# A change to a kernel

A Trainium2 kernel in Tile for eight cores. Each change is traced through the code before it is run; then its result is given, and at the end why.

## The inputs

From the reference program:

~~~python
kernel_name = 'mk_macaron_d1_jaxref_r8_6e2d94'
~~~

The reference program's inputs, by name, type and shape, before any split over the cores:

~~~text
L0_attn_x: bfloat16 [1, 2048, 128]
L0_attn_norm1_w: bfloat16 [128]
L0_attn_norm1_b: bfloat16 [128]
L0_attn_norm2_w: bfloat16 [128]
L0_attn_norm2_b: bfloat16 [128]
L0_attn_wq: bfloat16 [128, 128]
L0_attn_wk: bfloat16 [128, 128]
L0_attn_wv: bfloat16 [128, 128]
L0_attn_wo: bfloat16 [128, 128]
L0_attn_w1: bfloat16 [512, 128]
L0_attn_b1: bfloat16 [512]
L0_attn_w2: bfloat16 [128, 512]
L0_attn_b2: bfloat16 [128]
L0_attn_ls1: bfloat16 [128]
L0_attn_ls2: bfloat16 [128]
L0_ffn_Wr: bfloat16 [128, 8]
L0_ffn_Wu: bfloat16 [7, 128, 512]
L0_ffn_Wg: bfloat16 [7, 128, 512]
L0_ffn_Wd: bfloat16 [7, 512, 128]
L0_ffn_Wu_s: bfloat16 [128, 512]
L0_ffn_Wg_s: bfloat16 [128, 512]
L0_ffn_Wd_s: bfloat16 [512, 128]
~~~

## The kernel

This version passes the check below. Parts that the changes do not touch are left out, as marked.

~~~python
import numpy as np
import concourse.bass as bass
import concourse.tile as tile
from concourse import mybir
from concourse.kernels.custom_comms.mesh import tile_mesh_allgather_device
F = mybir.dt.float32
B = mybir.dt.bfloat16
H = mybir.dt.float16
I32 = mybir.dt.int32
ACT = mybir.ActivationFunctionType
OP = mybir.AluOpType
AX = mybir.AxisListType
EPS = 1e-5
WINDOW = 125
CAP = 64
NS = 7 * CAP
RT8 = float(np.sqrt(8.0))
def input_shard_spec():
    return {"L0_attn_x": (None, ("core_a", "core_b", "hbm"), None)}
def _consts():
    import ml_dtypes
    i = np.arange(128)
# ... lines 23 to 25 left out
    for e in range(128):
        j = e % 8
        if j < 4:
            rm[e + 4, e] = -1.0
        else:
            rm[e - 4, e] = 1.0
    own = ((i[None, :] - i[:, None] >= 0) & (i[None, :] - i[:, None] < WINDOW)).astype(np.float64)
    prev = ((i[None, :] + 128 - i[:, None]) < WINDOW).astype(np.float64)
    hd = i // 8
    before = (hd // 4) * 4 + (hd % 4 + 3) % 4
# ... lines 36 to 46 left out
    for c in range(8):
        t = np.arange(256) + c * 256
        f = t[None, :] * inv[i % 4][:, None]
        fh = (t[None, 0:128] - 128) * inv[i % 4][:, None]
        tabh[c] = np.concatenate([np.cos(fh), np.sin(fh)], 1)
        tab[c, :, 0:256] = np.cos(f)
        tab[c, :, 256:512] = np.sin(f)
        tab[c, :, 512:640] = prev * (1.0 if c > 0 else 0.0)
        tab[c, :, 640:642] = 1.0 if c > 0 else 0.0
    return c1, c2, cf, tab.astype(np.float16), tabh.astype(np.float16)
class K:
    pass
def rsqrt(k, out, v, eps):
    k.nc.vector.tensor_scalar(out, v, eps, None, OP.add)
    k.nc.gpsimd.tensor_tensor(out, out, k.mhalf[:, 0:out.shape[1]], OP.pow)
def early_stats(k, src):
    nc = k.nc
    nc.vector.bn_stats(k.st[:, 1, :], src[:, 1, :])
    nc.vector.bn_aggr(k.mv[:, 1, :], k.st[:, 1, :])
    rsqrt(k, k.r[:, 1:2], k.mv[:, 1, 1:2], EPS)
class Warm:
    def __init__(self, k):
        self.k, self.t = k, k.pp.tile([128, 512], F, name="warm", tag="a")
    def __call__(self, n):
        for _ in range(n):
            self.k.nc.tensor.matmul(self.t[:, 0:128], lhsT=self.k.ones[:], rhs=self.k.ones[:], start=True, stop=True)
class Acc:
    def __init__(self, nc):
        self.nc, self.start = nc, True
    def __call__(self, out, lhsT, rhs, stop=False):
        self.nc.tensor.matmul(out, lhsT=lhsT, rhs=rhs, start=self.start, stop=stop, skip_group_check=True)
        self.start = False
def moe(k, src, last, hooks, warm):
    nc, tc, wp, pp, dp = k.nc, k.tc, k.wp, k.pp, k.dp
    sfx = "_m2" if last else "_m1"
    def hook(n):
        if n in hooks:
            hooks[n]()
    st, mv, r = k.st, k.mv, k.r
    z = dp.tile([128, 2, 128], B, name="z" + sfx)
    m = dp.tile([128, 2], F, name="m" + sfx)
    mb = m[:].unsqueeze(2).broadcast_to([128, 2, 8])
    oh = dp.tile([128, 2, 8], B, name="oh" + sfx)
    def stats(b):
        nc.vector.bn_stats(st[:, b, :], src[:, b, :])
        nc.vector.bn_aggr(mv[:, b, :], st[:, b, :])
    def onehot():
        nc.vector.reduce_max(m[:], L[:], axis=AX.X)
        nc.vector.tensor_tensor(oh[:], L[:], mb, OP.is_ge)
    def zb(b):
        nc.vector.tensor_scalar(z[:, b, :], src[:, b, :], mv[:, b, 0:1], r[:, b:b + 1], OP.subtract, OP.mult)
        nc.tensor.transpose(zp[:, b * 128:(b + 1) * 128], z[:, b, :], k.ident)
    zp = pp.tile([128, 256], B, name="zp", tag="b")
    R = pp.tile([128, 2, 8], F, name="R", tag="b")
    nc.tensor.matmul(R[:], lhsT=k.ones[0:1, :], rhs=k.base[0:1, 0:2, :], start=True, stop=False)
    if last:
        L = k.L
        onehot()
        k.late_x2()
        nc.vector.bn_stats(st[:, 0, :], src[:, 0, :])
    else:
        tp = pp.tile([128, 256], B, name="tpb", tag="b")
        xT = dp.tile([128, 256], B, name="xTb")
        for b in range(2):
            nc.tensor.transpose(tp[:, b * 128:(b + 1) * 128], src[:, b, :], k.ident)
        warm(4)
        stats(0)
        stats(1)
        rsqrt(k, r[:], mv[:, :, 1], EPS)
        hook("router")
        nc.vector.tensor_copy(xT[:], tp[:])
        L = pp.tile([128, 2, 8], F, name="L", tag="b")
        for b in range(2):
            nc.tensor.matmul(L[:, b, :], lhsT=xT[:, b * 128:(b + 1) * 128], rhs=k.Wr_hi[:], start=True, stop=False)
            nc.tensor.matmul(L[:, b, :], lhsT=xT[:, b * 128:(b + 1) * 128], rhs=k.Wr_lo[:], start=False, stop=True)
        warm(3)
        onehot()
    nc.tensor.matmul(R[:], lhsT=k.ustrict, rhs=oh[:], start=False, stop=False)
    nc.tensor.matmul(R[:, 1, :], lhsT=k.ones[:], rhs=oh[:, 0, :], start=False, stop=True)
    warm(11 if last else 3)
    sl = dp.tile([128, 2, 8], F, name="sl" + sfx)
    slot = dp.tile([128, 2], F, name="slot" + sfx)
    ta = dp.tile([128, 2, 8], F, name="ta" + sfx)
    tb = dp.tile([128, 2, 8], F, name="tb" + sfx)
    P = dp.tile([128, 2, NS], B, name="P" + sfx)
    slot_h = dp.tile([128, 2], H, name="sloth" + sfx)
    zT = dp.tile([128, 256], B, name="zT" + sfx)
    srow = pp.tile([128, 256], F, name="srow", tag="b")
    xg = [pp.tile([128, w], F, name="xg", tag="b") for w in (4 * CAP, 3 * CAP)]
    xs = dp.tile([128, NS], B, name="xs" + sfx)
    def pm(lo, hi):
        for b in range(2):
            nc.vector.tensor_scalar(P[:, b, lo:hi], k.iota_h[:, lo:hi], slot[:, b:b + 1], None, OP.is_equal)
    def gather(i):
        lo, hi = ((0, 4 * CAP), (4 * CAP, NS))[i]
        for b in range(2):
            nc.tensor.matmul(xg[i][:], lhsT=z[:, b, :], rhs=P[:, b, lo:hi], start=(b == 0), stop=(b == 1))
    if last:
        nc.vector.tensor_tensor(sl[:], oh[:], R[:], OP.mult)
        nc.vector.bn_aggr(mv[:, 0, :], st[:, 0, :])
        nc.vector.tensor_reduce(slot[:], sl[:], axis=AX.X, op=OP.add)
        rsqrt(k, r[:, 0:1], mv[:, 0, 1:2], EPS)
        nc.vector.tensor_tensor(ta[:], mb, L[:], OP.subtract)
        zb(1)
        warm(4)
        pm(0, 4 * CAP)
        zb(0)
    else:
        zb(0)
        nc.vector.tensor_tensor(sl[:], oh[:], R[:], OP.mult)
        zb(1)
        warm(4)
        nc.vector.tensor_reduce(slot[:], sl[:], axis=AX.X, op=OP.add)
        nc.vector.tensor_tensor(ta[:], mb, L[:], OP.subtract)
        pm(0, 4 * CAP)
    nc.scalar.copy(zT[:], zp[:])
    gather(0)
    pm(4 * CAP, NS)
    gather(1)
    nc.vector.tensor_copy(slot_h[:], slot[:])
    nc.gpsimd.tensor_tensor(ta[:], ta[:], r[:].unsqueeze(2).broadcast_to([128, 2, 8]), OP.mult)
    nc.scalar.copy(xs[:, 0:4 * CAP], xg[0][:])
    nc.scalar.activation(tb[:], ta[:], ACT.Tanh, scale=0.5)
    nc.vector.tensor_copy(xs[:, 4 * CAP:], xg[1][:])
    hs = dp.tile([128, 4, 256], B, name="hs" + sfx)
    tiles = {}
    def shA(cc):
        ag, au = tiles["s", cc] = [pp.tile([128, 512], F, name="a", tag="a") for _ in range(2)]
        for a, W in ((ag, k.Wg_s), (au, k.Wu_s)):
            for c in range(2):
                nc.tensor.matmul(a[:, c * 256:(c + 1) * 256], lhsT=W[:, 2 * cc + c::4], rhs=zT[:], start=True, stop=True)
    def shS(cc):
        ag, au = tiles["s", cc]
        s = dp.tile([128, 512], B, name="s" + sfx, tag="s", bufs=3)
        nc.scalar.activation(s[:], ag[:], ACT.Silu)
        nc.vector.scalar_tensor_tensor(hs[:, 2 * cc:2 * cc + 2, :].rearrange("p c t -> p (c t)"), s[:], 0.5, au[:], OP.mult, OP.mult)
    shA(0)
    nc.gpsimd.tensor_scalar(ta[:], tb[:], 1.0, None, OP.add)
    nc.gpsimd.tensor_scalar(tb[:], tb[:], -1.0, 1.0, OP.mult, OP.add)
    nc.vector.reciprocal(ta[:], ta[:])
    nc.gpsimd.tensor_tensor(ta[:], ta[:], tb[:], OP.mult)
    shS(0)
    shA(1)
    for b in range(2):
        nc.tensor.matmul(srow[:, b * 128:(b + 1) * 128], lhsT=slot_h[:, b:b + 1].broadcast_to([128, 128]), rhs=k.ident, start=True, stop=True)
    p = dp.tile([128, 2], F, name="p" + sfx)
    nc.vector.tensor_reduce(p[:], ta[:], axis=AX.X, op=OP.add)
    ph = dp.tile([128, 2], H, name="ph" + sfx)
# ... lines 195 to 197 left out
    srow_h = dp.tile([128, 256], H, name="srowh" + sfx)
    nc.scalar.copy(srow_h[:], srow[:])
    PT = dp.tile([128, 4, 256], B, name="PT" + sfx)
    tok = (lambda b: slice(b, None, 2)) if last else (lambda b: slice(b * 128, (b + 1) * 128))
    y = dp.tile([128, 4, 128], B, name="y" + sfx)
    ps = dp.tile([128, 4], F, name="psl" + sfx)
    pq = pp.tile([128, 4], F, name="pq", tag="b")
    yp = pp.tile([128, 4, 128], F, name="yp", tag="b")
    acc = pp.tile([128, 2, 128], F, name="acc", tag="b")
    add = Acc(nc)
    hts = {}
    NE = (2, 2, 2, 1)
    if last:
        k.oh2 = oh
    else:
        k.oh1 = oh
    def eA(g):
        ag, au = tiles["e", g] = [pp.tile([128, 512], F, name="a", tag="a") for _ in range(2)]
        for a, W in ((ag, k.Wg), (au, k.Wu)):
            for i in range(NE[g]):
                e = 2 * g + i
                for c in range(4):
                    o = (i * 4 + c) * CAP
                    nc.tensor.matmul(a[:, o:o + CAP], lhsT=W[:, e, c::4], rhs=xs[:, e * CAP:(e + 1) * CAP], start=True, stop=True)
    def eS(g):
        (ag, au), w = tiles["e", g], NE[g] * CAP
        s = dp.tile([128, 512], B, name="s" + sfx, tag="s", bufs=3)
        nc.scalar.activation(s[:, 0:4 * w], ag[:, 0:4 * w], ACT.Silu)
        h = hts[g] = dp.tile([128, 512], B, name="h" + sfx, tag="h", bufs=3)
        nc.vector.tensor_tensor(h[:, 0:4 * w], s[:, 0:4 * w], au[:, 0:4 * w], OP.mult)
    def eD(g):
        for i in range(NE[g]):
            for c in range(4):
                o = (i * 4 + c) * CAP
                nc.tensor.matmul(yp[i * CAP:(i + 1) * CAP, g, :], lhsT=hts[g][:, o:o + CAP], rhs=k.Wd[:, 2 * g + i, c, :], start=(c == 0), stop=(c == 3))
    def eY(g):
        w = NE[g] * CAP
        nc.scalar.activation(y[0:w, g, :], yp[0:w, g, :], ACT.Copy, scale=ps[0:w, g:g + 1])
    def eC(g):
        w = NE[g] * CAP
        for b in range(2):
            add(acc[:, b, :], PT[0:w, g, tok(b)], y[0:w, g, :], stop=(g == 3))
    def ePT(g):
        w = NE[g] * CAP
        eng = nc.gpsimd if g else nc.vector
        eng.tensor_scalar(PT[0:w, g, :], srow_h[0:w, :], float(g * 128), k.iota_p[0:w, 0:1], OP.subtract, OP.is_equal)
    eA(0)
    for gg in range(4):
# ... lines 246 to 261 left out
    eY(0)
    if last:
        for b in range(2):
            for q in range(2):
                add(acc[64 * q:64 * q + 64, b, :], k.ident_f[:, b::2], src[:, q, :])
        eA(3)
        eD(1)
# ... lines 269 to 271 left out
        flags(k)
    else:
        add(acc[:], k.ident, src[:])
        hook("prep")
        eD(1)
# ... lines 277 to 286 left out
    eC(3)
    return acc
def flags(k):
    nc, dp = k.nc, k.dp
    cnt = k.pp.tile([128, 48], F, name="cnt", tag="b")
    nc.tensor.matmul(cnt[:], lhsT=k.ones[0:1, :], rhs=k.lim[:], start=True, stop=False)
    for i, oh in enumerate((k.oh1, k.oh2)):
        for b in range(2):
            nc.tensor.matmul(cnt[:, 8 * i:8 * i + 8], lhsT=k.ones[:], rhs=oh[:, b, :], start=False, stop=False)
    nc.tensor.matmul(cnt[:, 16:48], lhsT=k.ones[:], rhs=k.bad, start=False, stop=True)
    fl = dp.tile([128, 2], F, name="fl")
    flb = dp.tile([128, 2], B, name="flb")
    nc.vector.tensor_reduce(fl[:, 0:1], cnt[:, 0:16], axis=AX.X, op=OP.add)
    nc.vector.reduce_max(fl[:, 1:2], cnt[:], axis=AX.X)
    nc.vector.tensor_scalar(flb[:], fl[:, 0:1].broadcast_to([128, 2]), float(512 - 2 * (7 * CAP + 4096)), fl[:, 1:2], OP.subtract, OP.max)
    tile_mesh_allgather_device(k.tc, k.flx[:], flb[:], "R p f -> S p R f", replica_groups=[list(range(8))])
def attention(k, x1, hooks):
    nc, tc, wp, pp, dp = k.nc, k.tc, k.wp, k.pp, k.dp
    warm = Warm(k)
    st = dp.tile([128, 2, 6], F, name="sta")
    mv = dp.tile([128, 2, 2], F, name="mva")
    for b in range(2):
        nc.vector.bn_stats(st[:, b, :], x1[:, b, :])
    for b in range(2):
        nc.vector.bn_aggr(mv[:, b, :], st[:, b, :])
    r1 = dp.tile([128, 2], F, name="r1")
    r12 = dp.tile([128, 2], F, name="r12")
    rsqrt(k, r12[:], mv[:, :, 1], EPS * EPS / (1.0 + EPS))
    rsqrt(k, r1[:], mv[:, :, 1], EPS)
    x1s = dp.tile([128, 2, 128], F, name="x1s")
    nc.vector.tensor_copy(x1s[:], x1[:])
    hooks["weights"]()
    hooks["ffn_w1"]()
    warm(2)
    zh = dp.tile([128, 2, 128], B, name="zh")
    zhp = pp.tile([128, 256], B, name="zhp", tag="b")
    hT = dp.tile([128, 256], B, name="hT")
    for b in range(2):
        nc.vector.tensor_scalar(zh[:, b, :], x1[:, b, :], mv[:, b, 0:1], r12[:, b:b + 1], OP.subtract, OP.mult)
        nc.tensor.transpose(zhp[:, b * 128:(b + 1) * 128], zh[:, b, :], k.ident)
    hooks["ffn_w2"]()
    nc.vector.tensor_scalar(hT[:], zhp[:], k.vec[:, 0:1], k.vec[:, 1:2], OP.mult, OP.add)
    zr = dp.tile([128, 2, 128], F, name="zr")
    raw = pp.tile([128, 2, 256], F, name="raw", tag="b")
    rot = pp.tile([128, 2, 256], F, name="rot", tag="b")
# ... lines 332 to 334 left out
    vp = pp.tile([128, 2, 128], F, name="vp", tag="b")
# ... lines 336 to 338 left out
    sq = dp.tile([128, 2, 256], B, name="sq")
    trot = dp.tile([128, 2, 256], B, name="trot")
    traw = dp.tile([128, 2, 256], B, name="traw")
    kqr = dp.tile([128, 2, 256], B, name="kqr")
    kr, qr = kqr[:, 0, :], kqr[:, 1, :]
    kmx = dp.tile([128, 2], F, name="kmx")
    kq = dp.tile([128, 2], F, name="kq")
# ... lines 346 to 349 left out
    nc.vector.tensor_copy(k.hflag[:], k.tab[:, 640:641])
    nc.gpsimd.tensor_scalar(k.qmaskh[:], k.qmask, k.hflag[:, 0:1], None, OP.mult)
    knqn = pp.tile([128, 2, 2, 128], F, name="knqn", tag="b")
    kn, qn = knqn[:, 0], knqn[:, 1]
    nc.tensor.matmul(knqn[:], lhsT=k.bdrot, rhs=sq[:], start=True, stop=True)
    nc.scalar.copy(hx[:, 128:256], vp[:, 1, :])
    warm(8)
    nc.vector.tensor_tensor(traw[:], raw[:], cos, OP.mult)
    nc.vector.reduce_max(kmx[:], kn, axis=AX.X)
# ... lines 359 to 361 left out
    km = dp.tile([128, 4, 3, 128], B, name="km")
    va = dp.tile([128, 3, 16, 9], B, name="va")
    nc.gpsimd.memset(va[:, :, :, 8:9], 1.0)
    qm = dp.tile([128, 2, 2, 128], B, name="qm")
    bnd = dp.tile([128, 2, 128], F, name="bnd")
    def shift_a(qb):
        nc.scalar.activation(bnd[:, qb, :], qn[:, qb, :], ACT.Ln, scale=kq[:, qb:qb + 1], bias=k.tiny[:, 0:1])
        nc.scalar.activation(bnd[:, qb, :], bnd[:, qb, :], ACT.Exp, scale=0.5)
    def shift_b(qb, q, eng):
        eng.tensor_scalar(qm[:, qb, q, :], qr[:, qb * 128:qb * 128 + 128], (k.meven, k.modd)[q], (k.codd, k.ceven)[q], OP.mult, OP.add)
    def shift_c(qb):
        for q, mk in ((0, k.nodd), (1, k.neven)):
            nc.vector.scalar_tensor_tensor(qm[:, qb, q, :], bnd[:, qb, :], mk, qm[:, qb, q, :], OP.mult, OP.add)
    kr2 = kr.rearrange("p (b t) -> p b t", b=2)
    def qmk(j):
        j = j % 4
        return k.qmask[:, j:j + 1]
    shift_a(1)
    shift_b(1, 0, nc.gpsimd)
    shift_b(1, 1, nc.vector)
    nc.vector.tensor_scalar(km[:, 0, 1:3, :], kr2, qmk(0), qmk(1), OP.mult, OP.add)
# ... lines 383 to 385 left out
    shift_c(1)
    nc.gpsimd.tensor_copy(hx[:, 256:257], kmx[:, 1:2])
    nc.gpsimd.tensor_copy(hx[:, 0:128], kr[:, 128:256])
    nc.vector.tensor_copy(va[:, 1:3, :, 0:8], vp[:].rearrange("p b (h d) -> p b h d", d=8))
    with tc.collective(replica_groups=[list(range(8))], shared_outs=[k.every[:]], sems=1) as cc:
        (recv,) = cc.sems
        cc.remote_dma_broadcast_einops(k.every[:], hx[:], remote_sem=recv, repeat="R p f -> S p R f")
        for q in range(2):
            shift_b(0, q, nc.gpsimd)
        cc.wait_inc(recv, 16, acquire=[k.every[:]])
    halo = lambda a, b: k.every[:, bass.ds(k.hslot, 1), a:b].rearrange("p a f -> p (a f)")
    nc.gpsimd.tensor_scalar(kq[:, 0:1], halo(256, 257), k.hflag[:, 0:1], kmx[:, 0:1], OP.mult, OP.max)
    for j in range(4):
        nc.gpsimd.tensor_scalar(km[:, j, 0, :], halo(0, 128), k.qmaskh[:, j:j + 1], qmk(j + 1), OP.mult, OP.add)
    nc.gpsimd.tensor_copy(va[:, 0, :, 0:8], halo(128, 256).rearrange("p (h d) -> p h d", d=8))
    for b in (1, 0):
        nc.gpsimd.tensor_scalar(zr[:, b, :], x1s[:, b, :], mv[:, b, 0:1], r1[:, b:b + 1], OP.subtract, OP.mult)
    for b in (1, 0):
        nc.gpsimd.tensor_tensor(x1s[:, b, :], x1s[:, b, :], k.b2bc[:], OP.add)
    xb = dp.tile([128, 2, 128], F, name="xb")
    h2T = dp.tile([128, 2, 128], B, name="h2T")
    chunks = [(qb, kb, g) for qb, kb in ((1, 1), (1, 2), (0, 1), (0, 0)) for g in range(4)]
    sc, Pt, ops, opa = {}, {}, {}, {}
    def cS(c):
        for i in range(2):
            sc[c + i] = pp.tile([128, 512], F, name="s", tag="a")
        for j in range(4):
            for i in range(2):
                qb, kb, g = chunks[c + i]
                nc.tensor.matmul(sc[c + i][:, j * 128:(j + 1) * 128], lhsT=km[32 * g:32 * g + 32, j, kb, :],
                                 rhs=qm[32 * g:32 * g + 32, qb, j % 2, :], start=True, stop=True)
    def cE(c):
        P = Pt[c] = dp.tile([128, 4, 128], B, name="Pa", tag="Pa", bufs=8)
        nc.scalar.activation(P[:].rearrange("p h q -> p (h q)"), sc[c][:], ACT.Exp, scale=1.0 / RT8)
    def cM(c):
        qb, kb, g = chunks[c]
        mask = k.own if kb == qb + 1 else (k.tab[:, 512:640] if qb == 0 else k.prev)
        nc.vector.tensor_tensor(Pt[c][:], Pt[c][:], mask.unsqueeze(1).broadcast_to([128, 4, 128]), OP.mult)
    def cV(c):
        qb, kb, g = chunks[c]
        if qb not in ops:
            ops[qb] = pp.tile([128, 16, 9], F, name="op", tag="b")
            opa[qb] = Acc(nc)
        for h in range(4):
            opa[qb](ops[qb][:, g * 4 + h, :], Pt[c][:, h, :], va[:, kb, g * 4 + h, :], stop=(c % 8 >= 4))
    rd = dp.tile([128, 2, 16], F, name="rd")
    bad = dp.tile([128, 2, 16], B, name="bad")
    k.bad = bad[:].rearrange("p a b -> p (a b)")
    o = dp.tile([128, 2, 128], B, name="o")
    oT = dp.tile([128, 2, 128], B, name="oT")
    st2 = dp.tile([128, 2, 6], F, name="st2")
    mv2 = dp.tile([128, 2, 2], F, name="mv2")
    rb = dp.tile([128, 2], F, name="rb")
    zb = dp.tile([128, 2, 128], B, name="zb")
    fps, fos = {}, {}
    xbT = dp.tile([128, 2, 128], F, name="xbT")
    def t1(qb):
        op = ops[qb]
        nc.vector.reciprocal(rd[:, qb, :], op[:, :, 8])
        nc.gpsimd.tensor_scalar(bad[:, qb, :], rd[:, qb, :], 1e30, None, OP.is_gt)
        nc.vector.tensor_tensor(o[:, qb, :].rearrange("p (h d) -> p h d", d=8), op[:, :, 0:8], rd[:, qb, :].unsqueeze(2).broadcast_to([128, 16, 8]), OP.mult)
    aos = {}
    def t2a(qb):
        ao = aos[qb] = pp.tile([128, 128], F, name="ao", tag="b")
        nc.tensor.matmul(ao[:], lhsT=k.ident_f[:], rhs=zr[:, qb, :], start=True, stop=False)
    def t2(qb):
        oTp = pp.tile([128, 128], B, name="oTp", tag="b")
        nc.tensor.transpose(oTp[:], o[:, qb, :], k.ident)
        nc.vector.tensor_copy(oT[:, qb, :], oTp[:])
        nc.tensor.matmul(aos[qb][:], lhsT=oT[:, qb, :], rhs=k.woT[:], start=False, stop=True)
    def t3(qb):
        ao = aos[qb]
        nc.vector.bn_stats(st2[:, qb, :], ao[:])
        nc.vector.bn_aggr(mv2[:, qb, :], st2[:, qb, :])
        rsqrt(k, rb[:, qb:qb + 1], mv2[:, qb, 1:2], EPS)
        nc.vector.tensor_tensor(xb[:, qb, :], x1s[:, qb, :], ao[:], OP.add)
    def t4(qb):
        nc.vector.tensor_scalar(zb[:, qb, :], aos[qb][:], mv2[:, qb, 0:1], rb[:, qb:qb + 1], OP.subtract, OP.mult)
        zbp = pp.tile([128, 128], B, name="zbp", tag="b")
        nc.tensor.transpose(zbp[:], zb[:, qb, :], k.ident)
        return zbp
    def t4b(qb):
        fp = fps[qb] = pp.tile([128, 4, 128], F, name="fp", tag="a")
        fadd = fps[qb, 0] = Acc(nc)
        for c in range(4):
            fadd(fp[:, c, :], k.b1row[0:1, c::4], k.ones[0:1, :])
    def t5(qb, zbp):
        nc.vector.tensor_scalar(h2T[:, qb, :], zbp[:], k.vec[:, 2:3], k.vec[:, 3:4], OP.mult, OP.add)
        for c in range(4):
            fps[qb, 0](fps[qb][:, c, :], k.w1T[:, c, :], h2T[:, qb, :], stop=True)
    def t6a(qb):
        xbp = pp.tile([128, 128], F, name="xbp", tag="b")
        nc.tensor.transpose(xbp[:], xb[:, qb, :], k.ident_f[:])
        return xbp
    def t6b(qb, xbp):
        nc.vector.tensor_copy(xbT[:, qb, :], xbp[:])
    def t6(qb):
        t6b(qb, t6a(qb))
    cS(0)
    cS(2)
    def step(c):
        if c == 3:
            hooks["router2"]()
        elif c == 9:
            t1(1)
            t2a(1)
        elif c == 12:
            t2(1)
        elif c == 14:
            t2a(0)
    for c in range(16):
        cE(c)
        if c == 3:
            nc.scalar.activation(bnd[:, 0, :], qn[:, 0, :], ACT.Ln, scale=kq[:, 0:1], bias=k.tiny[:, 0:1])
        if c == 4:
            nc.scalar.activation(bnd[:, 0, :], bnd[:, 0, :], ACT.Exp, scale=0.5)
        if c == 15:
            nc.scalar.preload_act_table(ACT.Gelu)
        if c == 5:
            shift_c(0)
        cM(c)
        if c > 1:
            cV(c - 2)
        if c % 2 == 1 and c + 3 < 16:
            cS(c + 3)
        step(c)
    cV(14)
    cV(15)
    t3(1)
    t4b(1)
    t1(0)
    zbp = t4(1)
    t2(0)
    xbp = t6a(1)
    t5(1, zbp)
    fT = dp.tile([128, 2, 4, 128], B, name="fT")
    nc.scalar.activation(fT[:, 1], fps[1][:], ACT.Gelu)
    warm = Warm(k)
    t3(0)
    t6b(1, xbp)
    t4b(0)
    warm(4)
    x2 = dp.tile([128, 2, 128], F, name="x2")
    k.L = pp.tile([128, 2, 8], F, name="L2", tag="b")
    def f0(qb):
        fo = fos[qb] = pp.tile([128, 128], F, name="fo", tag="b")
        nc.tensor.matmul(k.L[:, qb, :], lhsT=xbT[:, qb, :], rhs=k.Wr_c[:], start=True, stop=False)
    def f1(qb):
        fo = fos[qb]
        for c in range(4):
            nc.tensor.matmul(k.L[:, qb, :], lhsT=fT[:, qb, c, :], rhs=k.w2r[:, c, :], start=False, stop=(c == 3))
        for c in range(4):
            nc.tensor.matmul(fo[:], lhsT=fT[:, qb, c, :], rhs=k.w2T[:, c, :], start=(c == 0), stop=(c == 3))
    f0(1)
    zbp = t4(0)
    xbp = t6a(0)
    f1(1)
    t5(0, zbp)
    nc.vector.tensor_tensor(x2[:, 1, :], fos[1][:], xb[:, 1, :], OP.add)
    t6b(0, xbp)
    f0(0)
    warm(3)
    nc.scalar.activation(fT[:, 0], fps[0][:], ACT.Gelu)
    nc.scalar.preload_act_table(ACT.Silu)
    k.pre(x2)
    f1(0)
    k.late_x2 = lambda: nc.vector.tensor_tensor(x2[:, 0, :], fos[0][:], xb[:, 0, :], OP.add)
    return x2, warm
def dense_moe(k, src, nb, dst):
    nc, pp, dp = k.nc, k.pp, k.dp
    def tile(shape, dt, name):
        return dp.tile(shape, dt, name="dm_" + name, tag="dm_" + name, bufs=1)
    for b in range(nb):
        x = src[:, b, :]
        st, mv, r = tile([128, 6], F, "st"), tile([128, 2], F, "mv"), tile([128, 1], F, "r")
        nc.vector.bn_stats(st[:], x)
        nc.vector.bn_aggr(mv[:], st[:])
        rsqrt(k, r[:], mv[:, 1:2], EPS)
        tp = pp.tile([128, 128], F, name="dm_tp", tag="b")
        nc.tensor.transpose(tp[:], x, k.ident_f[:])
        xT = tile([128, 128], F, "xT")
        nc.vector.tensor_copy(xT[:], tp[:])
        L = pp.tile([128, 8], F, name="dm_L", tag="b")
        nc.tensor.matmul(L[:], lhsT=xT[:], rhs=k.Wr_c[:], start=True, stop=True)
        m, oh, ta, tb, p = tile([128, 1], F, "m"), tile([128, 8], F, "oh"), tile([128, 8], F, "ta"), tile([128, 8], F, "tb"), tile([128, 1], F, "p")
        nc.vector.reduce_max(m[:], L[:], axis=AX.X)
        nc.vector.tensor_tensor(oh[:], L[:], m[:].broadcast_to([128, 8]), OP.is_ge)
        nc.vector.tensor_tensor(oh[:], oh[:], k.first[:], OP.mult)
        nc.vector.reduce_max(p[:], oh[:], axis=AX.X)
        nc.vector.tensor_tensor(oh[:], k.first[:], p[:].broadcast_to([128, 8]), OP.is_equal)
        nc.vector.tensor_tensor(ta[:], m[:].broadcast_to([128, 8]), L[:], OP.subtract)
        nc.vector.tensor_scalar(ta[:], ta[:], r[:, 0:1], None, OP.mult)
        nc.scalar.activation(tb[:], ta[:], ACT.Tanh, scale=0.5)
        nc.vector.tensor_scalar(ta[:], tb[:], 1.0, None, OP.add)
        nc.vector.reciprocal(ta[:], ta[:])
        nc.vector.tensor_scalar(tb[:], tb[:], -1.0, 1.0, OP.mult, OP.add)
        nc.vector.tensor_tensor(ta[:], ta[:], tb[:], OP.mult)
        nc.vector.tensor_reduce(p[:], ta[:], axis=AX.X, op=OP.add)
        nc.vector.reciprocal(p[:], p[:])
        nc.vector.tensor_scalar(oh[:], oh[:], p[:, 0:1], None, OP.mult)
        z = tile([128, 128], B, "z")
        nc.vector.tensor_scalar(z[:], x, mv[:, 0:1], r[:, 0:1], OP.subtract, OP.mult)
        zp = pp.tile([128, 128], B, name="dm_zp", tag="b")
        nc.tensor.transpose(zp[:], z[:], k.ident)
        zT = tile([128, 128], B, "zT")
        nc.vector.tensor_copy(zT[:], zp[:])
        nc.vector.tensor_copy(dst[:, b, :], x)
        for e in range(8):
            up, gp = (pp.tile([128, 512], F, name="dm_a", tag="a") for _ in range(2))
            for t, W in ((gp, k.Wg_s[:] if e == 7 else k.Wg[:, e, :]), (up, k.Wu_s[:] if e == 7 else k.Wu[:, e, :])):
                for c in range(4):
                    nc.tensor.matmul(t[:, c * 128:(c + 1) * 128], lhsT=W[:, c::4], rhs=zT[:], start=True, stop=True)
            s, h = tile([128, 512], B, "s"), tile([128, 512], B, "h")
            nc.scalar.activation(s[:], gp[:], ACT.Silu)
            nc.vector.tensor_tensor(h[:], s[:], up[:], OP.mult)
            yp = pp.tile([128, 128], F, name="dm_y", tag="b")
            for c in range(4):
                nc.tensor.matmul(yp[:], lhsT=h[:, c * 128:(c + 1) * 128], rhs=k.Wd_s[:, c, :] if e == 7 else k.Wd[:, e, c, :], start=(c == 0), stop=(c == 3))
            nc.vector.scalar_tensor_tensor(dst[:, b, :], yp[:], 0.5 if e == 7 else oh[:, e:e + 1], dst[:, b, :], OP.mult, OP.add)
def slow_path(k, xt, xo):
    nc, pp, dp = k.nc, k.pp, k.dp
    def tile(shape, dt, name, bufs=1):
        return dp.tile(shape, dt, name="sl_" + name, tag="sl_" + name, bufs=bufs)
    xf = tile([128, 3, 128], F, "xf")
    x1 = tile([128, 3, 128], F, "x1")
    tile_mesh_allgather_device(k.tc, k.every_x[:], xt[:, 1, :], "R p f -> S p R f", replica_groups=[list(range(8))])
    nc.gpsimd.tensor_copy(xf[:, 0, :], k.every_x[:, bass.ds(k.hslot, 1), :].rearrange("p a f -> p (a f)"))
    nc.vector.tensor_copy(xf[:, 1:3, :], xt[:])
    dense_moe(k, xf, 3, x1)
    st, mv, r1, r12 = tile([128, 3, 6], F, "st"), tile([128, 3, 2], F, "mv"), tile([128, 3], F, "r1"), tile([128, 3], F, "r12")
    hp = pp.tile([128, 384], B, name="sl_hp", tag="b")
    zh, hT = tile([128, 128], B, "zh", 2), tile([128, 384], B, "hT")
    for b in range(3):
        nc.vector.bn_stats(st[:, b, :], x1[:, b, :])
        nc.vector.bn_aggr(mv[:, b, :], st[:, b, :])
        rsqrt(k, r12[:, b:b + 1], mv[:, b, 1:2], EPS * EPS / (1.0 + EPS))
        rsqrt(k, r1[:, b:b + 1], mv[:, b, 1:2], EPS)
        nc.vector.tensor_scalar(zh[:], x1[:, b, :], mv[:, b, 0:1], r12[:, b:b + 1], OP.subtract, OP.mult)
        nc.tensor.transpose(hp[:, b * 128:(b + 1) * 128], zh[:], k.ident)
    nc.vector.tensor_scalar(hT[:], hp[:], k.vec[:, 0:1], k.vec[:, 1:2], OP.mult, OP.add)
    rope = tile([128, 2, 384], B, "rope")
    t0, t1 = tile([128, 384], F, "t0"), tile([128, 384], F, "t1")
    for q, w in ((0, k.wkT), (1, k.wqT)):
        for i, t in ((0, t0), (1, t1)):
            ps = pp.tile([128, 384], F, name="sl_p", tag="b")
# ... lines 631 to 634 left out
    vp = pp.tile([128, 3, 128], F, name="sl_v", tag="b")
# ... lines 636 to 642 left out
    add = tile([128, 2, 256], F, "add")
    pm = tile([128, 128], B, "pm")
    nc.vector.tensor_copy(pm[:], k.tab[:, 512:640])
    for qb in range(2):
        mp = pp.tile([128, 256], B, name="sl_m", tag="b")
        nc.tensor.transpose(mp[:, 0:128], pm[:] if qb == 0 else k.prev, k.ident)
        nc.tensor.transpose(mp[:, 128:256], k.own, k.ident)
        nc.vector.tensor_scalar(add[:, qb, :], mp[:], -1.0, 1e30, OP.add, OP.mult)
    x2 = tile([128, 2, 128], F, "x2")
    for qb in range(2):
        o = tile([128, 128], B, "o")
        for h in range(16):
            g, j = h // 4, h % 4
            s = pp.tile([128, 256], F, name="sl_s", tag="a")
# ... lines 657 to 663 left out
            tp = pp.tile([128, 256], B, name="sl_t", tag="b")
            PT = tile([128, 256], B, "PT")
# ... lines 666 to 668 left out
            op = pp.tile([128, 8], F, name="sl_o", tag="b")
# ... lines 670 to 672 left out
        tp = pp.tile([128, 128], B, name="sl_t2", tag="b")
# ... lines 674 to 676 left out
        ao = pp.tile([128, 128], F, name="sl_ao", tag="b")
        nc.tensor.matmul(ao[:], lhsT=oT[:], rhs=k.woT[:], start=True, stop=True)
        b1, zb, h2 = tile([128, 128], F, "b1"), tile([128, 128], B, "zb"), tile([128, 128], B, "h2")
        st2, mv2, rb = tile([128, 6], F, "st2"), tile([128, 2], F, "mv2"), tile([128, 1], F, "rb")
        nc.vector.tensor_scalar(b1[:], x1[:, qb + 1, :], mv[:, qb + 1, 0:1], r1[:, qb + 1:qb + 2], OP.subtract, OP.mult)
        nc.vector.tensor_tensor(b1[:], b1[:], ao[:], OP.add)
        nc.vector.bn_stats(st2[:], b1[:])
        nc.vector.bn_aggr(mv2[:], st2[:])
        rsqrt(k, rb[:], mv2[:, 1:2], EPS)
        nc.vector.tensor_scalar(zb[:], b1[:], mv2[:, 0:1], rb[:, 0:1], OP.subtract, OP.mult)
        nc.tensor.transpose(tp[:], zb[:], k.ident)
        nc.vector.tensor_scalar(h2[:], tp[:], k.vec[:, 2:3], k.vec[:, 3:4], OP.mult, OP.add)
        fp = pp.tile([128, 4, 128], F, name="sl_fp", tag="b")
        fT = tile([128, 4, 128], B, "fT")
        for c in range(4):
            nc.tensor.matmul(fp[:, c, :], lhsT=k.w1T[:, c, :], rhs=h2[:], start=True, stop=False)
            nc.tensor.matmul(fp[:, c, :], lhsT=k.b1row[0:1, c::4], rhs=k.ones[0:1, :], start=False, stop=True)
        nc.scalar.activation(fT[:], fp[:], ACT.Gelu)
        fo = pp.tile([128, 128], F, name="sl_fo", tag="b")
        for c in range(4):
            nc.tensor.matmul(fo[:], lhsT=fT[:, c, :], rhs=k.w2T[:, c, :], start=(c == 0), stop=False)
        nc.tensor.matmul(fo[:], lhsT=k.ones[0:1, :], rhs=k.b2s[0:1, :], start=False, stop=True)
        nc.vector.tensor_tensor(b1[:], b1[:], x1[:, qb + 1, :], OP.add)
        nc.vector.tensor_tensor(x2[:, qb, :], b1[:], fo[:], OP.add)
    x3 = tile([128, 2, 128], F, "x3")
    dense_moe(k, x2, 2, x3)
    for b in range(2):
        for q in range(2):
            yp = pp.tile([64, 128], F, name="sl_y", tag="b")
            nc.tensor.matmul(yp[:], lhsT=k.ident_f[:, b::2], rhs=x3[:, q, :], start=True, stop=True)
            nc.vector.tensor_copy(xo[64 * q:64 * q + 64, b, :], yp[:])
def kernel(tc, ins, outs):
# ... lines 709 to 719 left out
    with tc.sbuf_pool(name="w", bufs=1) as wp, tc.sbuf_pool(name="d", bufs=1) as dp, tc.psum_pool(name="ps", bufs=1) as pp0, \
            tc.manual_schedule(engines={nc.tensor.engine, nc.vector.engine, nc.scalar.engine, nc.gpsimd.engine}):
        k.wp, k.dp = wp, dp
        class PP:
            def tile(self, shape, dt, name, tag):
                return pp0.tile(shape, dt, name=name, tag=tag, bufs=4)
        k.pp = pp = PP()
        xt = wp.tile([128, 2, 128], B, name="xt")
        nc.sync.dma_start(out=xt[:], in_=i_["x"][0].rearrange("(b p) d -> p b d", p=128))
        c1t = wp.tile([128, 256], B, name="c1t")
        nc.scalar.dma_start(out=c1t[:], in_=c1_d[:])
        k.ident, k.ustrict = c1t[:, 0:128], c1t[:, 128:256]
        Wr = wp.tile([128, 8], B, name="Wr")
        nc.sync.dma_start(out=Wr[:], in_=i_["Wr"])
        k.Wu_s = wp.tile([128, 512], B, name="Wu_s")
        k.Wg_s = wp.tile([128, 512], B, name="Wg_s")
        k.Wd_s = wp.tile([128, 4, 128], B, name="Wd_s")
# ... lines 737 to 739 left out
        cft = wp.tile([128, 12], F, name="cft")
        nc.gpsimd.dma_start(out=cft[:], in_=cf_d[:])
        k.iota_p, k.qmask, k.meven, k.modd = cft[:, 0:1], cft[:, 1:5], cft[:, 5:6], cft[:, 6:7]
        k.ceven, k.codd, k.neven, k.nodd, k.tiny = (cft[:, 7 + j:8 + j] for j in range(5))
        vrow = wp.tile([6, 128], B, name="vrow")
        k.b1row = wp.tile([1, 512], B, name="b1row")
        br = wp.tile([1, 2, 128], B, name="br")
        k.Wu = wp.tile([128, 7, 512], B, name="Wu")
        k.Wg = wp.tile([128, 7, 512], B, name="Wg")
        k.Wd = wp.tile([128, 7, 4, 128], B, name="Wd")
        k.tab = wp.tile([128, 642], H, name="tab")
        c2t = wp.tile([128, 512], B, name="c2t")
        k.rm2, k.own, k.prev, k.bdrot = c2t[:, 0:128], c2t[:, 128:256], c2t[:, 256:384], c2t[:, 384:512]
        wsm = {n: wp.tile([128, 128], B, name=n + "_sb") for n in ("wk", "wq", "wv", "wo")}
        w1s = wp.tile([128, 4, 128], B, name="w1s")
        w2s = wp.tile([128, 512], B, name="w2s")
        def load_experts(lo, hi):
            nc.sync.dma_start(out=k.Wg[:, lo:hi, :], in_=i_["Wg"][lo:hi].rearrange("e p f -> p e f"))
            small()
            nc.sync.dma_start(out=k.Wu[:, lo:hi, :], in_=i_["Wu"][lo:hi].rearrange("e p f -> p e f"))
            small()
            nc.sync.dma_start(out=k.Wd[:, lo:hi, :, :], in_=i_["Wd"][lo:hi].rearrange("e (p c) d -> p e c d", c=4))
            small()
        smalls = [(vrow[j:j + 1, :], n) for j, n in enumerate(["norm1_w", "norm1_b", "norm2_w", "norm2_b", "ls1", "ls2"])]
        smalls += [(k.b1row[:], "b1"), (br[:, 0, :], "b2"), (br[:, 1, :], "ls2")]
        def small():
            if smalls:
                dst, n = smalls.pop(0)
                nc.sync.dma_start(out=dst, in_=i_[n].unsqueeze(0))
# ... lines 769 to 781 left out
        k.tabh = wp.tile([128, 256], H, name="tabh")
        nc.sync.dma_start(out=k.tabh[:], in_=tabh_d[bass.ds(pid, 1), :, :].rearrange("a p f -> (a p) f"))
        gpid = nc.gpsimd.partition_id()
        k.hslot = nc.gpsimd.snap((gpid + 7) % 8)
        k.ones = wp.tile([128, 128], B, name="ones")
        nc.vector.memset(k.ones[:], 1.0)
        k.first = wp.tile([128, 8], F, name="first")
        for e in range(8):
            nc.vector.memset(k.first[:, e:e + 1], float(8 - e))
        k.mhalf = wp.tile([128, 2], F, name="mhalf")
        nc.vector.memset(k.mhalf[:], -0.5)
        mcol = wp.tile([128, 128], B, name="mcol")
        nc.vector.memset(mcol[:], 1.0 / 128.0)
        k.base = wp.tile([1, 2, 8], B, name="base")
        for e in range(8):
            nc.vector.memset(k.base[:, :, e:e + 1], float(CAP * e) if e < 7 else 16384.0)
        k.iota_h = wp.tile([128, NS], H, name="iota_h")
        nc.gpsimd.iota(k.iota_h[:], pattern=[[1, NS]], base=0, channel_multiplier=0, allow_small_or_imprecise_dtypes=True)
        warm = Warm(k)
        warm(18)
        wm = pp.tile([128, 8], F, name="wm", tag="b")
        nc.tensor.matmul(wm[:], lhsT=mcol[:], rhs=Wr[:], start=True, stop=True)
        k.Wr_c = wp.tile([128, 8], F, name="Wr_c")
        k.Wr_hi = wp.tile([128, 8], B, name="Wr_hi")
        k.Wr_lo = wp.tile([128, 8], B, name="Wr_lo")
        k.ident_f = wp.tile([128, 128], F, name="ident_f")
        k.vec = wp.tile([128, 6], F, name="vec")
        k.wkT = wp.tile([128, 256], B, name="wkT")
        k.wqT = wp.tile([128, 256], B, name="wqT")
        k.wvT = wp.tile([128, 128], B, name="wvT")
        k.woT = wp.tile([128, 128], B, name="woT")
        k.w1T = wp.tile([128, 4, 128], B, name="w1T")
        k.w2T = wp.tile([128, 4, 128], B, name="w2T")
        k.w2r = wp.tile([128, 4, 8], B, name="w2r")
        k.b2s = wp.tile([1, 128], B, name="b2s")
        k.hx = wp.tile([128, 258], B, name="hx")
        k.every = wp.tile([128, 8, 258], B, name="every_h")
        k.qmaskh = wp.tile([128, 4], F, name="qmaskh")
        k.every_x = wp.tile([128, 8, 128], B, name="every_x")
        k.hflag = wp.tile([128, 1], F, name="hflag")
        k.b2bc = wp.tile([128, 128], F, name="b2bc")
        w2x = wp.tile([128, 512], B, name="w2x")
        wos = wp.tile([128, 128], B, name="wos")
        def router():
            nc.vector.tensor_tensor(k.Wr_c[:], Wr[:], wm[:], OP.subtract)
            nc.vector.tensor_copy(k.Wr_hi[:], k.Wr_c[:])
            nc.vector.tensor_tensor(k.Wr_lo[:], k.Wr_c[:], k.Wr_hi[:], OP.subtract)
        def prep():
            vp_ = pp.tile([128, 6], B, name="vecp", tag="b")
            nc.tensor.transpose(vp_[:], vrow[:], k.ident[0:6, 0:6])
            nc.vector.tensor_copy(k.vec[:], vp_[:])
            nc.vector.tensor_scalar(k.vec[:, 0:1], k.vec[:, 0:1], float((1.0 + EPS) ** -0.5), None, OP.mult)
            nc.gpsimd.tensor_copy(k.ident_f[:], k.ident)
            nc.gpsimd.memset(k.hx[:, 256:258], 0.0)
            nc.gpsimd.tensor_tensor(k.b2s[:], br[:, 0, :], br[:, 1, :], OP.mult)
            b2p = pp.tile([128, 128], F, name="b2p", tag="b")
            nc.tensor.matmul(b2p[:], lhsT=k.ones[0:1, :], rhs=k.b2s[:], start=True, stop=True)
            nc.scalar.copy(k.b2bc[:], b2p[:])
        def weights():
            for n, dst in (("wk", k.wkT), ("wq", k.wqT)):
                t = pp.tile([128, 256], F, name="wtp", tag="b")
                nc.tensor.matmul(t[:, 0:128], lhsT=wsm[n][:], rhs=k.ident, start=True, stop=True)
                nc.tensor.matmul(t[:, 128:256], lhsT=wsm[n][:], rhs=k.rm2, start=True, stop=True)
                nc.scalar.copy(dst[:], t[:])
            t = pp.tile([128, 128], B, name="wtp2", tag="b")
            nc.tensor.transpose(t[:], wsm["wv"][:], k.ident)
            nc.scalar.copy(k.wvT[:], t[:])
            nc.scalar.preload_act_table_set("natural_log_exp_and_others")
            nc.vector.tensor_scalar(w2x[:], w2s[:], k.vec[:, 5:6], None, OP.mult)
            nc.vector.tensor_scalar(wos[:], wsm["wo"][:], k.vec[:, 4:5], None, OP.mult)
        def ffn_w1():
            t = pp.tile([128, 4, 128], B, name="wtp3", tag="b")
            for c in range(4):
                nc.tensor.transpose(t[:, c, :], w1s[:, c, :], k.ident)
            nc.scalar.copy(k.w1T[:], t[:])
        def ffn_w2():
            t = pp.tile([128, 5, 128], B, name="wtp4", tag="b")
            for c in range(4):
                nc.tensor.transpose(t[:, c, :], w2x[:, c::4], k.ident)
            nc.tensor.transpose(t[:, 4, :], wos[:], k.ident)
            nc.scalar.copy(k.w2T[:], t[:, 0:4, :])
            nc.scalar.copy(k.woT[:], t[:, 4, :])
        def router2():
            t = pp.tile([128, 4, 8], F, name="w2rp", tag="b")
            for c in range(4):
                nc.tensor.matmul(t[:, c, :], lhsT=w2x[:, c::4], rhs=k.Wr_hi[:], start=True, stop=False)
                nc.tensor.matmul(t[:, c, :], lhsT=w2x[:, c::4], rhs=k.Wr_lo[:], start=False, stop=True)
            nc.vector.tensor_copy(k.w2r[:], t[:])
        def ln_tiles(sfx):
            k.st = dp.tile([128, 2, 6], F, name="st" + sfx)
            k.mv = dp.tile([128, 2, 2], F, name="mv" + sfx)
            k.r = dp.tile([128, 2], F, name="r" + sfx)
        def pre(x2):
            ln_tiles("_m2")
            early_stats(k, x2)
        k.pre = pre
        ln_tiles("_m1")
        k.lim = wp.tile([1, 48], B, name="lim")
        nc.gpsimd.memset(k.lim[:], 0.0)
        nc.gpsimd.memset(k.lim[:, 0:16], float(-CAP))
        nc.gpsimd.memset(k.lim[:, 7:16:8], -4096.0)
        k.flx = wp.tile([128, 8, 2], B, name="flx")
        k.xo = wp.tile([128, 256], B, name="xob")
        x1 = moe(k, xt, False, {"router": router, "prep": prep}, warm)
        x2, warm = attention(k, x1, {"weights": weights, "ffn_w1": ffn_w1, "ffn_w2": ffn_w2, "router2": router2})
        acc = moe(k, x2, True, {}, warm)
        fm = wp.tile([1, 1], F, name="fm")
        fi = wp.tile([1, 1], I32, name="fi")
        nc.vector.reduce_max(fm[:], k.flx[0:1], axis=AX.XY)
# ... lines 891 to 893 left out
        every = wp.tile([128, 8, 256], B, name="every")
        def exchange():
            tile_mesh_allgather_device(tc, every[:], xo[:], "R p f -> S p R f", replica_groups=[list(range(8))])
            nc.sync.dma_start(out=out[0].rearrange("(r p b) d -> p r (b d)", p=128, b=2), in_=every[:])
# ... lines 898 to 903 left out
~~~

## The check

Each version is built for the chip and then run in the instruction-level simulator with its race detector on. The run must end, and the outputs must be finite and agree with the reference within bounds. A version can fail by a data race, a semaphore race, a deadlock, NaN or inf, wrong values, a read of memory that it has not written, or a refusal by the build. The simulator fills memory that was never written with NaN and refuses most reads of bytes that still belong to an earlier tile. Tile gives a tile its slot at its first write; tiles of one tag take their slots in the order in which the code first writes them, while other ready work may be reordered; a deadlock over slots is found when the kernel is built.

## Change 1, to the kernel above

~~~diff
--- before.py
+++ after.py
@@ -61,7 +61,7 @@
     k.nc.gpsimd.tensor_tensor(out, out, k.mhalf[:, 0:out.shape[1]], OP.pow)
 def early_stats(k, src):
     nc = k.nc
-    nc.vector.bn_stats(k.st[:, 1, :], src[:, 1, :])
+    nc.vector.bn_stats(k.st[:, 1, :], src)
     nc.vector.bn_aggr(k.mv[:, 1, :], k.st[:, 1, :])
     rsqrt(k, k.r[:, 1:2], k.mv[:, 1, 1:2], EPS)
 class Warm:
@@ -93,8 +93,9 @@
     def onehot():
         nc.vector.reduce_max(m[:], L[:], axis=AX.X)
         nc.vector.tensor_tensor(oh[:], L[:], mb, OP.is_ge)
-    def zb(b):
-        nc.vector.tensor_scalar(z[:, b, :], src[:, b, :], mv[:, b, 0:1], r[:, b:b + 1], OP.subtract, OP.mult)
+    def zn(b):
+        nc.vector.tensor_scalar(z[:, b, :], k.x2p[b] if last else src[:, b, :], mv[:, b, 0:1], r[:, b:b + 1], OP.subtract, OP.mult)
+    def zt(b):
         nc.tensor.transpose(zp[:, b * 128:(b + 1) * 128], z[:, b, :], k.ident)
     zp = pp.tile([128, 256], B, name="zp", tag="b")
     R = pp.tile([128, 2, 8], F, name="R", tag="b")
@@ -102,8 +103,8 @@
     if last:
         L = k.L
         onehot()
-        k.late_x2()
-        nc.vector.bn_stats(st[:, 0, :], src[:, 0, :])
+        zn(1)
+        nc.vector.bn_stats(st[:, 0, :], k.x2p[0])
     else:
         tp = pp.tile([128, 256], B, name="tpb", tag="b")
         xT = dp.tile([128, 256], B, name="xTb")
@@ -147,14 +148,17 @@
         nc.vector.tensor_reduce(slot[:], sl[:], axis=AX.X, op=OP.add)
         rsqrt(k, r[:, 0:1], mv[:, 0, 1:2], EPS)
         nc.vector.tensor_tensor(ta[:], mb, L[:], OP.subtract)
-        zb(1)
+        zt(1)
         warm(4)
         pm(0, 4 * CAP)
-        zb(0)
+        zn(0)
+        zt(0)
     else:
-        zb(0)
+        zn(0)
+        zt(0)
         nc.vector.tensor_tensor(sl[:], oh[:], R[:], OP.mult)
-        zb(1)
+        zn(1)
+        zt(1)
         warm(4)
         nc.vector.tensor_reduce(slot[:], sl[:], axis=AX.X, op=OP.add)
         nc.vector.tensor_tensor(ta[:], mb, L[:], OP.subtract)
@@ -166,6 +170,9 @@
     nc.vector.tensor_copy(slot_h[:], slot[:])
     nc.gpsimd.tensor_tensor(ta[:], ta[:], r[:].unsqueeze(2).broadcast_to([128, 2, 8]), OP.mult)
     nc.scalar.copy(xs[:, 0:4 * CAP], xg[0][:])
+    if last:
+        for b in range(2):
+            nc.scalar.copy(src[:, b, :], k.x2p[b])
     nc.scalar.activation(tb[:], ta[:], ACT.Tanh, scale=0.5)
     nc.vector.tensor_copy(xs[:, 4 * CAP:], xg[1][:])
     hs = dp.tile([128, 4, 256], B, name="hs" + sfx)
@@ -448,9 +455,11 @@
     def t2a(qb):
         ao = aos[qb] = pp.tile([128, 128], F, name="ao", tag="b")
         nc.tensor.matmul(ao[:], lhsT=k.ident_f[:], rhs=zr[:, qb, :], start=True, stop=False)
-    def t2(qb):
+    def t2p(qb):
         oTp = pp.tile([128, 128], B, name="oTp", tag="b")
         nc.tensor.transpose(oTp[:], o[:, qb, :], k.ident)
+        return oTp
+    def t2(qb, oTp):
         nc.vector.tensor_copy(oT[:, qb, :], oTp[:])
         nc.tensor.matmul(aos[qb][:], lhsT=oT[:, qb, :], rhs=k.woT[:], start=False, stop=True)
     def t3(qb):
@@ -490,7 +499,7 @@
             t1(1)
             t2a(1)
         elif c == 12:
-            t2(1)
+            t2(1, t2p(1))
         elif c == 14:
             t2a(0)
     for c in range(16):
@@ -514,8 +523,9 @@
     t3(1)
     t4b(1)
     t1(0)
+    oTp = t2p(0)
     zbp = t4(1)
-    t2(0)
+    t2(0, oTp)
     xbp = t6a(1)
     t5(1, zbp)
     fT = dp.tile([128, 2, 4, 128], B, name="fT")
@@ -529,27 +539,27 @@
     k.L = pp.tile([128, 2, 8], F, name="L2", tag="b")
     def f0(qb):
         fo = fos[qb] = pp.tile([128, 128], F, name="fo", tag="b")
+        nc.tensor.matmul(fo[:], lhsT=k.ident_f[:], rhs=xb[:, qb, :], start=True, stop=False)
         nc.tensor.matmul(k.L[:, qb, :], lhsT=xbT[:, qb, :], rhs=k.Wr_c[:], start=True, stop=False)
     def f1(qb):
         fo = fos[qb]
         for c in range(4):
             nc.tensor.matmul(k.L[:, qb, :], lhsT=fT[:, qb, c, :], rhs=k.w2r[:, c, :], start=False, stop=(c == 3))
         for c in range(4):
-            nc.tensor.matmul(fo[:], lhsT=fT[:, qb, c, :], rhs=k.w2T[:, c, :], start=(c == 0), stop=(c == 3))
+            nc.tensor.matmul(fo[:], lhsT=fT[:, qb, c, :], rhs=k.w2T[:, c, :], start=False, stop=(c == 3))
     f0(1)
     zbp = t4(0)
     xbp = t6a(0)
     f1(1)
     t5(0, zbp)
-    nc.vector.tensor_tensor(x2[:, 1, :], fos[1][:], xb[:, 1, :], OP.add)
     t6b(0, xbp)
     f0(0)
-    warm(3)
+    warm(1)
     nc.scalar.activation(fT[:, 0], fps[0][:], ACT.Gelu)
     nc.scalar.preload_act_table(ACT.Silu)
-    k.pre(x2)
+    k.x2p = [fos[0][:], fos[1][:]]
+    k.pre()
     f1(0)
-    k.late_x2 = lambda: nc.vector.tensor_tensor(x2[:, 0, :], fos[0][:], xb[:, 0, :], OP.add)
     return x2, warm
 def dense_moe(k, src, nb, dst):
     nc, pp, dp = k.nc, k.pp, k.dp
@@ -834,9 +844,6 @@
             nc.gpsimd.tensor_copy(k.ident_f[:], k.ident)
             nc.gpsimd.memset(k.hx[:, 256:258], 0.0)
             nc.gpsimd.tensor_tensor(k.b2s[:], br[:, 0, :], br[:, 1, :], OP.mult)
-            b2p = pp.tile([128, 128], F, name="b2p", tag="b")
-            nc.tensor.matmul(b2p[:], lhsT=k.ones[0:1, :], rhs=k.b2s[:], start=True, stop=True)
-            nc.scalar.copy(k.b2bc[:], b2p[:])
         def weights():
             for n, dst in (("wk", k.wkT), ("wq", k.wqT)):
                 t = pp.tile([128, 256], F, name="wtp", tag="b")
@@ -867,13 +874,16 @@
                 nc.tensor.matmul(t[:, c, :], lhsT=w2x[:, c::4], rhs=k.Wr_hi[:], start=True, stop=False)
                 nc.tensor.matmul(t[:, c, :], lhsT=w2x[:, c::4], rhs=k.Wr_lo[:], start=False, stop=True)
             nc.vector.tensor_copy(k.w2r[:], t[:])
+            b2p = pp.tile([128, 128], F, name="b2p", tag="b")
+            nc.tensor.matmul(b2p[:], lhsT=k.ones[0:1, :], rhs=k.b2s[:], start=True, stop=True)
+            nc.vector.tensor_copy(k.b2bc[:], b2p[:])
         def ln_tiles(sfx):
             k.st = dp.tile([128, 2, 6], F, name="st" + sfx)
             k.mv = dp.tile([128, 2, 2], F, name="mv" + sfx)
             k.r = dp.tile([128, 2], F, name="r" + sfx)
-        def pre(x2):
+        def pre():
             ln_tiles("_m2")
-            early_stats(k, x2)
+            early_stats(k, k.x2p[1])
         k.pre = pre
         ln_tiles("_m1")
         k.lim = wp.tile([1, 48], B, name="lim")
~~~

### Trace

1. The diff, hunk by hunk.
 - `early_stats`: `bn_stats` reads the passed AP (`fos[1]`, PSUM tag "b") instead of SBUF `src[:, 1, :]`.
 - `zb` splits into `zn` (vector, writes `z`) and `zt` (transpose into `zp`). With `last` the source is `k.x2p[b]`.
 - `moe` with `last`: `late_x2` is replaced by `zn(1)`, and `bn_stats` reads `k.x2p[0]`.
 - The call sites of `zb` become `zn`/`zt` pairs, except `zb(1)` with `last`, which becomes `zt(1)` alone.
 - After the copy of `xg[0]`, two scalar copies move `k.x2p[b]` into `src` (`x2`).
 - `t2` splits into `t2p` (transpose to `oTp`) and `t2`. At the tail, `t2p(0)` comes before `t4(1)`.
 - `f0` adds `ident_f` × `xb` into `fo` with start, and `f1` accumulates with `start=False`. The `x2` adds go, and `warm(3)` becomes `warm(1)`.
 - `prep` loses the `b2p` matmul and the copy into `k.b2bc`; `router2` gains them, with the copy on vector. `pre` loses its argument.

2. `early_stats`: `k.pre()` runs after `k.x2p = [fos[0][:], fos[1][:]]`, so the name exists. `fos[1]` is [128, 128] F, and `f1(1)` has already issued its final stop matmul. Vector reading one PSUM input is legal. Tile orders the read after that matmul. `st[:, 1, :]` is created by `ln_tiles("_m2")` just before. Closed.

3. `zn` with `last`: the inputs are one PSUM tensor plus SBUF scalars `mv` and `r`. The Trainium skill limits a VectorE instruction to one PSUM tensor input and does not count pointer scalars, so this is legal. `zn(1)` needs `mv[:, 1]` and `r[:, 1:2]`, which `early_stats` writes. `zn(0)` comes after `rsqrt(k, r[:, 0:1], ...)`, which follows `bn_aggr(mv[:, 0, :], ...)`. `zt(1)` reads `z[:, 1]`, written earlier by `zn(1)`. In the first call `src` is `xt`, since `k.x2p[b] if last` is not evaluated there. Closed.

4. `x2` itself: its first write is now the pair `nc.scalar.copy(src[:, b, :], k.x2p[b])`. Is `src` read before that? With `last`, the statistics and `zn` read `x2p`. The next read is `add(acc[64 * q:...], k.ident_f[:, b::2], src[:, q, :])`, later in the text. Closed for the printed lines.

5. The `fo` accumulation. `f0(1)` writes ident × `xb[:, 1]` with `start=True` over the whole `fo` tile, and `f1(1)` adds four terms with the last one stopping. `fo` and `k.L` are separate tiles and so separate banks; the interleaved `start=True` on `k.L` does not clear the bits of `fo`. The sum is the old `x2`. `xb[:, 1]` is written in `t3(1)`, before `f0(1)`; `xb[:, 0]` in `t3(0)`, before `f0(0)`. Both are F with an F `ident_f`. Closed.

6. Slots of tag "b", four in all. First writes near the end of attention run `fo(1)`, `L2`, `zbp(0)`, `xbp(0)`, `fo(0)`, then `R`, `zp`, `xg0`, `xg1`. `fo(1)` is now held until the scalar copies.
 - At `zbp(0)`: `ao(0)`, `fo(1)`, `L2` and one free slot.
 - At `xbp(0)`: `ao(0)` has been read for the last time by `t4(0)`, so its slot can come back.
 - At `fo(0)`: `fo(1)` and `L2` are live; `zbp(0)` and `xbp(0)` end with `t5(0)` and `t6b(0)`.
 - At `R`: `fo(1)`, `L2`, `fo(0)`, `R` make four.
 - At `zp`: `R` ends at the `sl` product and `L2` at the `ta` subtract, both ahead of `zt(1)`.
 - At `xg0`: the other of those two slots. At `xg1`: the slot of `zp`, freed by `nc.scalar.copy(zT[:], zp[:])`.
 With slots taken from a free pool no cycle forms. Under strict rotation `fo(0)` would wait on `fo(1)`; a free pool is what the allocator uses, so that does not arise.

7. `t2p(0)` before `t4(1)`: `ao(1)`, `ao(0)`, `oTp`, `zbp(1)` are four, after `t1(0)` ends `ops[0]`. `xbp` of `t6a(1)` takes the slot of `ao(1)`, read last in `t4(1)`, or of `oTp`, read by the copy in `t2(0)`; both stand earlier in the code. The transpose reads `o[:, 0]`, written by `t1(0)` just before. Closed.

8. The moved `b2bc`. Who writes it before its first read? `k.b2bc = wp.tile([128, 128], F, name="b2bc")` only declares it. Formerly `prep`, called as `hook("prep")` in the first `moe`, wrote it with `nc.scalar.copy(k.b2bc[:], b2p[:])`. That line is gone. The only printed writer is now `nc.vector.tensor_copy(k.b2bc[:], b2p[:])` in `router2`.

9. Where does `router2` run? In `step(c)`: `if c == 3: hooks["router2"]()`, inside `for c in range(16)`. The reader is `nc.gpsimd.tensor_tensor(x1s[:, b, :], x1s[:, b, :], k.b2bc[:], OP.add)` for b = 1, then 0. It stands right after the `zr` loop, before `chunks`, before `cS(0)` and before the loop over c. So the two reads are traced first, and the write comes only at trip 3.

10. Could Tile's ordering rescue it? Dependencies follow the order of tracing: a read followed by a write is a write-after-read edge, so the vector copy is held back until the gpsimd adds have read. No schedule puts the copy first. The omitted attention lines lie around the projections and masks and cannot be judged. The printed diff moves the sole visible writer.

11. What is met: the tile's tag has one slot, which the tile receives at its first write, so at the add it has no written bytes at all. Either the read is refused as unwritten, or it yields NaN fill in `x1s`, which `t3` would carry through `xb` into both `fo` and the logits. The first event is the read itself.

12. The other half of that hunk: `b2p` in `router2` reads `k.b2s`, written by `prep`, and `k.ones`; the vector copy from PSUM to SBUF is legal. Its one slot beside `w2rp` and `ops[1]` fits. These are sound but too late.

13. Weighing: the PSUM-resident `x2`, the transposes and the slots close. The read of `k.b2bc` ahead of its only writer is certain on every schedule. The forecast is a failure by a read of memory never written, ahead of any NaN in the output.

Verdict before the run: it reads memory that it has not written, or goes out of bounds (chance of passing: 3 in 100).

### Result

The version read memory that it had not written, or went out of bounds.

~~~text
concourse.bass_interp.WorkerFailure: Worker process crashed during simulation: 1 (exit code 1), 2 (exit code 1), 3 (exit code 1), 4 (exit code 1), 5 (exit code 1), 6 (exit code 1), 7 (exit code 1), 8 (exit code 1)
Worker 1 raised RuntimeError: Attempt to read data for sbuf tensor b2bc_234 (id: 52) accessed memory that's uninitialized
(The other workers' errors are in this exception's `raised`, and on stderr.)
~~~

## Trying a fix

Steps 8 to 11 found this fault. The message's `sbuf tensor b2bc_234` (id 52) is `k.b2bc`, read uninitialized by the Pool add into `x1s`. All eight workers stop because all run that add. A repair must place the add after the write in `router2`.

~~~diff
--- before.py
+++ after.py
@@ -408,6 +408,4 @@
     for b in (1, 0):
         nc.gpsimd.tensor_scalar(zr[:, b, :], x1s[:, b, :], mv[:, b, 0:1], r1[:, b:b + 1], OP.subtract, OP.mult)
-    for b in (1, 0):
-        nc.gpsimd.tensor_tensor(x1s[:, b, :], x1s[:, b, :], k.b2bc[:], OP.add)
     xb = dp.tile([128, 2, 128], F, name="xb")
     h2T = dp.tile([128, 2, 128], B, name="h2T")
@@ -496,4 +494,6 @@
         if c == 3:
             hooks["router2"]()
+            for b in (1, 0):
+                nc.gpsimd.tensor_tensor(x1s[:, b, :], x1s[:, b, :], k.b2bc[:], OP.add)
         elif c == 9:
             t1(1)
~~~

At trip 3 the adds follow the copy into `k.b2bc`, still after `zr` reads `x1s` and before `t3(1)` reads it. At `b2p`, tag "b" holds at most `knqn`, `ops[1]`, `w2rp` and `b2p`, which fits four slots. The longer lives of `fo(1)` and `fo(0)` also fit by the order of last reads. The remaining risk is a fault in the PSUM-resident `x2` that the early stop hid, or a reader in a left-out line. Chance of passing: 88 in 100.

The patched version passed the check.

The pass confirms that, with both adds behind the copy in `router2`, the simulator finds no unwritten read and no further fault; the patched version was not run on a chip. Moving the adds is not the only repair, as "must place the add after the write in `router2`" has it: a fill of `k.b2bc` traced ahead of the adds, as `prep` had it, would also serve. The patch cures the fault and leaves the change's own hunks whole. It gives up the adds' early place on Pool, ahead of the chunk loop. The printed lines show no other reader of `k.b2bc` to mend. The slot counts of the forecast agree with the build, though no run tested a hunk alone.

## Why change 1 failed

Tile takes dependencies from the traced order, so a write traced after a read is held behind that read and cannot supply it. The code order and the message bear this out here. Before the change, `hook("prep")` in the first `moe` filled the tile, before `attention` was traced. A chip would be harmed too: by the code, the adds would take whatever the SBUF held. Not run on a chip.

The trace in hindsight. The forecast was right, by steps 8 to 11.
Step 6 holds on a recount: `fo(1)`, `L2`, `fo(0)` and `R` are four, and the `sl` product and the `ta` subtract both stand ahead of `zt(1)` in the code. `srow` is declared before `xg` but first written after it, so the order given there is right.
Its "a free pool is what the allocator uses" agrees with the patched version, which was built with `fo(0)` first written while `fo(1)` was still held. The pass of the patched version, which leaves these PSUM hunks alone, settles the slot and accumulation doubts of steps 2 to 7 for the simulator.
Step 8 could count only the printed writers, and step 10 left the omitted attention lines open; the message confirms that none of them fills the whole of `b2bc` before the adds.

To carry over. When a change moves the filling of a constant tile from an early hook to a later one, find every reader of that tile and check that each is traced after the new call site.
